# RWKV time mixing multiplied by a top-1 expert feed-forward, with residual

A Trainium2 kernel in raw Bass, and a series of changes to it. Each change is traced through the code, then its result is given.

The kernel normalises 4096 tokens, stores the rows to `xn_rows`, and projects shifted mixes of them to `kT`, `vT` and `rT`. A gate picks one of 8 experts per token, and prefix sums sort the tokens into `NS` = 40 slots of 128 rows, handled as 10 turns of `RING` = 4. In each slot the Pool engine gathers rows and later scatters results, the tensor engine runs `layer1` and `layer2`, the scalar engine applies relu and sigmoid, and the vector engine multiplies in `gate_rows` and fills `sel_t[j]`, the 0/1 matrix that selects the expert's three bias rows. The decay scan of `attend` and the output projection of `project` run inside turns 1 to 9. All engines are ordered by counting semaphores such as `g_ready`, `layer1_in` and `hid_ready`, with thresholds computed from the turn `i` and the slot `j`.

## The inputs

The reference program's inputs, by name, type and shape:

~~~text
L0_attn_x: float32 [2, 2048, 128]
L0_attn_time_decay: float32 [16, 1]
L0_attn_time_first: float32 [16, 1]
L0_attn_time_mix: float32 [1, 1, 128]
L0_attn_Wk: float32 [128, 128]
L0_attn_Wv: float32 [128, 128]
L0_attn_Wr: float32 [128, 128]
L0_attn_Wo: float32 [128, 128]
L0_ffn_Wg: float32 [128, 8]
L0_ffn_bg: float32 [8]
L0_ffn_W1: float32 [8, 128, 512]
L0_ffn_b1: float32 [8, 512]
L0_ffn_W2: float32 [8, 512, 128]
L0_ffn_b2: float32 [8, 128]
~~~

## The kernel

This version passes the check below.

~~~python
from contextlib import ExitStack
import concourse.bass as bass
from concourse import mybir
F32 = mybir.dt.float32
BF16 = mybir.dt.bfloat16
F16 = mybir.dt.float16
I32 = mybir.dt.int32
ALU = mybir.AluOpType
ACT = mybir.ActivationFunctionType
AX = mybir.AxisListType
P = 128
BATCH, T = 2, 2048
TOK = BATCH * T
NT = TOK // P
BLK = 512
TPB = BLK // P
NB = TOK // BLK
NBB = NB // BATCH
HEADS = 16
HEAD = P // HEADS
E = 8
HID = 512
HC = HID // P
RING = 4
NS = -(-(NT + E - 1) // RING) * RING
TURNS = NS // RING
SPARE = NS * P
STAT = 6
LN_EPS = 1e-5
K_EPS = 1e-16
K_CLAMP = 60.0
TAYLOR = 9
SMALL_DECAY = 0.5
BR = 3 * E
class Steps:
    def __init__(self, eng, sem):
        self.eng, self.sem, self.n = eng, sem, 0
    def link(self, ins):
        ins.then_inc(self.sem, 1)
        self.n = self.n + 1
        self.eng.wait_ge(self.sem, self.n)
def mixture_kernel(nc, x, time_decay, time_first, time_mix, Wk, Wv, Wr, Wo, Wg, bg, W1, b1, W2, b2, out):
    ctx = ExitStack()
    with ctx:
        def sb(name, shape, dt=F32):
            return ctx.enter_context(nc.sbuf_tensor(name, shape, dt))
        def bank(name):
            return ctx.enter_context(nc.psum_tensor(name, [P, BLK], F32))
        def sem(name):
            return ctx.enter_context(nc.semaphore(name))
        xn_rows = nc.dram_tensor("xn_rows", [TOK, P], F32).ap()
        g_rows = nc.dram_tensor("g_rows", [TOK + SPARE, P], F32).ap()
        x_sb = sb("x_sb", [P, NT, P])
        xn_sb = sb("xn_sb", [P, NT, P])
        s_sb = xn_sb
        xnT = sb("xnT", [P, BATCH, T + 1])
        xmT = sb("xmT", [P, TOK])
        kT = sb("kT", [P, TOK])
        vT = sb("vT", [P, TOK])
        rT = sb("rT", [P, TOK])
        g_sb = kT[:, :].rearrange("p (n d) -> p n d", d=P)
        w1 = sb("w1", [P, E, HID])
        w2 = sb("w2", [P, E * HC, P])
        wnat = sb("wnat", [P, 4, P])
        wT = sb("wT", [P, 4, P])
        wg = sb("wg", [P, E])
        bgb = sb("bgb", [P, E])
        bias_nat = sb("bias_nat", [P, (E * HID + E * P) // P])
        bias_r = sb("bias_r", [P, 2, (E * HID + E * P) // P])
        bias_part = sb("bias_part", [P, 3, (E * HID + E * P) // P], BF16)
        bias_mat = sb("bias_mat", [BR, HID + P], BF16)
        tmix = sb("tmix", [P, 1])
        omt = sb("omt", [P, 1])
        tdec = sb("tdec", [P, 1])
        tfir = sb("tfir", [P, 1])
        dec = sb("dec", [P, 1])
        small = sb("small", [P, 1])
        large = sb("large", [P, 1])
        ydec = sb("ydec", [P, 1])
        minus_over_n = sb("minus_over_n", [P, TAYLOR])
        ytab = sb("ytab", [P, TAYLOR])
        ser = sb("ser", [P, 1])
        a_exp = sb("a_exp", [P, 1])
        a = sb("a", [P, 1])
        ef = sb("ef", [P, 1])
        ident = sb("ident", [P, P])
        upper = sb("upper", [P, P], BF16)
        ones = sb("ones", [P, P], BF16)
        keep = sb("keep", [P, NB])
        stats = sb("stats", [P, NT, STAT])
        msum = sb("msum", [P, NT])
        mdif = sb("mdif", [P, NT])
        var = sb("var", [P, NT])
        std = sb("std", [P, NT])
        rstd = sb("rstd", [P, NT])
        newt = sb("newt", [P, NT])
        nbias = sb("nbias", [P, NT])
        logit = sb("logit", [P, NT, E])
        lmax = sb("lmax", [P, NT])
        first = sb("first", [P, E])
        wsel = sb("wsel", [P, NT, E])
        wmax = sb("wmax", [P, NT])
        oh = sb("oh", [P, E, NT], BF16)
        going = sb("going", [P, E, NT])
        tot = sb("tot", [P, E, NT])
        incl = sb("incl", [P, E, NT])
        excl = sb("excl", [P, E, NT])
        cnt_i = sb("cnt_i", [P, 2, E], I32)
        tiles_f = sb("tiles_f", [P, E])
        one8 = sb("one8", [P, E])
        end_t = sb("end_t", [P, E])
        base_s = sb("base_s", [P, E])
        posw = sb("posw", [P, E, NT])
        pos = sb("pos", [P, NT])
        pos_i = sb("pos_i", [P, 3, NT], I32)
        hi_f = sb("hi_f", [P, NT])
        lo_f = sb("lo_f", [P, NT])
        iota_s = sb("iota_s", [P, NS])
        padrow = sb("padrow", [P, NS])
        iota_h = sb("iota_h", [P, P], F16)
        tokc = sb("tokc", [P, NT])
        ohlo = sb("ohlo", [P, NT, P], F16)
        ohhi = sb("ohhi", [P, 2, NT, NS], F16)
        inv = sb("inv", [P, 2, NS])
        gidx_f = sb("gidx_f", [P, NS])
        pad_f = sb("pad_f", [P, 2, NS])
        gidx = sb("gidx", [P, NS], I32)
        sidx = sb("sidx", [P, NS], I32)
        ecmp = sb("ecmp", [P, NS, E])
        esum = sb("esum", [P, NS])
        etab = sb("etab", [P, NS], I32)
        row_i = sb("row_i", [BR, 2], I32)
        row_e = sb("row_e", [BR, 1])
        sel = sb("sel", [BR, NS], BF16)
        gi = sb("gi", [P, RING], I32)
        si = sb("si", [P, RING], I32)
        xg = [sb(f"xg{j}", [P, P]) for j in range(RING)]
        xgT = [sb(f"xgT{j}", [P, P]) for j in range(2)]
        sel_t = [sb(f"sel_t{j}", [BR, P], BF16) for j in range(RING)]
        w1e = [sb(f"w1e{j}", [P, HID]) for j in range(2)]
        w2e = [sb(f"w2e{j}", [P, HID]) for j in range(2)]
        sgm = [sb(f"sgm{j}", [P, P]) for j in range(2)]
        gout = [sb(f"gout{j}", [P, P]) for j in range(RING)]
        zk = sb("zk", [P, BLK + 1])
        zkv = sb("zkv", [P, BLK + 1])
        ohhi_f = ohhi[:, :, :, :].rearrange("p a n s -> p (a n s)").bitcast(F32)
        hidT = [ohhi_f[:, m * HID:(m + 1) * HID] for m in range(2)]
        rw = sb("rw", [P, BLK])
        ohlo_f = ohlo[:, :, :].rearrange("p n s -> p (n s)").bitcast(F32)
        den, rden, num, signum = (ohlo_f[:, m * BLK:(m + 1) * BLK] for m in range(4))
        psX, psH0, psH1, psT0, psT1, psY, psS, psG = [bank(f"ps{i}") for i in range(8)]
        psH, psT = [psH0, psH1], [psT0, psT1]
        psXg, psYe = [psX, psT0], [psY, psT1]
        ld_x = [sem("ld_x0"), sem("ld_x1")]
        ld_proj = sem("ld_proj")
        ld_small = sem("ld_small")
        ld_w1 = sem("ld_w1")
        ld_w2 = sem("ld_w2")
        bias_rows_in = sem("bias_rows_in")
        consts = sem("consts")
        pool_step = sem("pool_step")
        dve_step = sem("dve_step")
        act_step = sem("act_step")
        bias_split = sem("bias_split")
        dec_ready = sem("dec_ready")
        omt_ready = sem("omt_ready")
        wT_ps = sem("wT_ps")
        wT_ready = sem("wT_ready")
        var_ready = sem("var_ready")
        std_ready = sem("std_ready")
        ln_ready = sem("ln_ready")
        xn_pool = sem("xn_pool")
        xn_dve = sem("xn_dve")
        xn_stored = sem("xn_stored")
        xnT_ps = sem("xnT_ps")
        xnT_ready = sem("xnT_ready")
        mixed_a = sem("mixed_a")
        xm_ready = sem("xm_ready")
        gates = sem("gates")
        oh_ready = sem("oh_ready")
        prefix_ready = sem("prefix_ready")
        onehots = sem("onehots")
        inv_ps = sem("inv_ps")
        idx_ready = sem("idx_ready")
        experts_ready = sem("experts_ready")
        kvr_ps = [sem("k_ps"), sem("v_ps"), sem("r_ps")]
        kvr_out = [sem("k_out"), sem("v_out"), sem("r_out")]
        gidx_staged = sem("gidx_staged")
        sidx_staged = sem("sidx_staged")
        gathered = [sem(f"gathered{j}") for j in range(RING)]
        scattered = [sem(f"scattered{j}") for j in range(RING)]
        xgT_ps = sem("xgT_ps")
        layer1_in = sem("layer1_in")
        hid_ps = sem("hid_ps")
        hid_ready = sem("hid_ready")
        sel_ready = sem("sel_ready")
        y_ps = sem("y_ps")
        sgm_ready = sem("sgm_ready")
        g_ready = sem("g_ready")
        sig_ready = sem("sig_ready")
        k_capped = sem("k_capped")
        k_ready = sem("k_ready")
        den_ready = sem("den_ready")
        den_eps = sem("den_eps")
        rw_ready = sem("rw_ready")
        s_ps = sem("s_ps")
        s_ready = sem("s_ready")
        g_loaded = [sem("g_loaded0"), sem("g_loaded1")]
        prod_ready = sem("prod_ready")
        out_pool = sem("out_pool")
        out_dve = sem("out_dve")
        stored = sem("stored")
        NCONST = 15
        x_v = x.rearrange("b (n p) d -> p (b n) d", p=P)
        out_v = out.rearrange("b (n p) d -> p (b n) d", p=P)
        xn_v = xn_rows.rearrange("(n p) d -> p n d", p=P)
        g_v = g_rows[0:TOK, :].rearrange("(n p) d -> p n d", p=P)
        HALF = NT // 2
        block = ctx.enter_context(nc.Block())
        @block.sync
        def _(sp):
            for b in range(BATCH):
                sp.dma_start(x_sb[:, b * HALF:(b + 1) * HALF, :],
                             x_v[:, b * HALF:(b + 1) * HALF, :]).then_inc(ld_x[b], 16)
            sp.wait_ge(ld_small, 16 * 7)
            sp.wait_ge(ld_proj, 16 * 4)
            sp.dma_start(w1[:, :, :], W1.rearrange("e d h -> d e h")).then_inc(ld_w1, 16)
            sp.dma_start(w2[:, :, :], W2.rearrange("e (c p) d -> p (e c) d", p=P)).then_inc(ld_w2, 16)
            sp.wait_ge(bias_split, 1)
            n1 = E * HID // P
            for j in range(3):
                rows = bias_mat[j * E:(j + 1) * E, :]
                sp.dma_start(rows[:, 0:HID].rearrange("e (p c) -> e p c", c=n1),
                             bias_part[:, j, 0:n1]).then_inc(bias_rows_in, 16)
                sp.dma_start(rows[:, HID:].rearrange("e (p c) -> e p c", c=E),
                             bias_part[:, j, n1:]).then_inc(bias_rows_in, 16)
            for b in range(BATCH):
                sp.wait_ge(xn_pool, NBB * (b + 1))
                sp.wait_ge(xn_dve, NBB * (b + 1))
                sp.dma_start(xn_v[:, b * HALF:(b + 1) * HALF, :],
                             xn_sb[:, b * HALF:(b + 1) * HALF, :]).then_inc(xn_stored, 16)
            for j in range(RING):
                sp.wait_ge(scattered[j], 16 * TURNS)
            sp.wait_ge(rw_ready, NB)
            for b in range(BATCH):
                sp.dma_start(g_sb[:, b * HALF:(b + 1) * HALF, :],
                             g_v[:, b * HALF:(b + 1) * HALF, :]).then_inc(g_loaded[b], 16)
            for c in range(NB):
                if c % 2:
                    sp.wait_ge(out_pool, c // 2 + 1)
                else:
                    sp.wait_ge(out_dve, c // 2 + 1)
                sp.dma_start(out_v[:, c * TPB:(c + 1) * TPB, :],
                             g_sb[:, c * TPB:(c + 1) * TPB, :]).then_inc(stored, 16)
            sp.wait_ge(stored, 16 * NB)
        @block.gpsimd
        def _(pool):
            g = nc.gpsimd
            step = Steps(pool, pool_step)
            step.link(g.memset(ident[:, :], 0.0))
            g.affine_select(out=ident[:, :], in_=ident[:, :], compare_op=ALU.not_equal, fill=1.0, base=0,
                            pattern=[[-1, P]], channel_multiplier=1).then_inc(consts, 1)
            step.link(g.memset(upper[:, :], 1.0))
            g.affine_select(out=upper[:, :], in_=upper[:, :], compare_op=ALU.is_gt, fill=0.0, base=0,
                            pattern=[[1, P]], channel_multiplier=-1).then_inc(consts, 1)
            g.memset(ones[:, :], 1.0).then_inc(consts, 1)
            step.link(g.memset(keep[:, :], 1.0))
            g.memset(keep[:, :].rearrange("p (b k) -> p b k", b=BATCH)[:, :, 0], 0.0).then_inc(consts, 1)
            step.link(g.memset(going[:, :, :], 1.0))
            g.memset(going[:, :, 0], 0.0).then_inc(consts, 1)
            g.memset(one8[:, :], 1.0).then_inc(consts, 1)
            g.memset(xnT[:, :, 0], 0.0).then_inc(consts, 1)
            for n in range(1, TAYLOR + 1):
                last = g.memset(minus_over_n[:, n - 1:n], -1.0 / n)
            last.then_inc(consts, 1)
            g.iota(first[:, :], pattern=[[-1, E]], base=E, channel_multiplier=0,
                   allow_small_or_imprecise_dtypes=True).then_inc(consts, 1)
            g.iota(iota_h[:, :], pattern=[[1, P]], base=0, channel_multiplier=0,
                   allow_small_or_imprecise_dtypes=True).then_inc(consts, 1)
            g.iota(iota_s[:, :], pattern=[[1, NS]], base=0, channel_multiplier=0,
                   allow_small_or_imprecise_dtypes=True).then_inc(consts, 1)
            g.iota(tokc[:, :], pattern=[[P, NT]], base=-TOK // 2, channel_multiplier=1,
                   allow_small_or_imprecise_dtypes=True).then_inc(consts, 1)
            g.iota(padrow[:, :], pattern=[[P, NS]], base=TOK, channel_multiplier=1,
                   allow_small_or_imprecise_dtypes=True).then_inc(consts, 1)
            g.iota(row_i[:, 0:1], pattern=[[0, 1]], base=0, channel_multiplier=1).then_inc(consts, 1)
            g.memset(zk[:, :], 0.0)
            g.memset(zkv[:, :], 0.0).then_inc(consts, 1)
            pool.wait_ge(ln_ready, 1)
            for k in range(NB):
                for j in range(2):
                    n = k * TPB + j
                    last = g.tensor_scalar(xn_sb[:, n, :], x_sb[:, n, :], rstd[:, n:n + 1], nbias[:, n:n + 1],
                                           ALU.mult, ALU.add)
                last.then_inc(xn_pool, 1)
            def counted(count):
                return count if isinstance(count, int) else pool.compute_val(count)
            def stage_gather(i, j):
                pool.wait_ge(xgT_ps, i * RING + (j + 2))
                g.tensor_copy(gi[:, j:j + 2], gidx[:, bass.ds((i + 1) * RING + j, 2)]).then_inc(gidx_staged, 1)
            def gather(i, j):
                staged = counted(i * 2 + (j // 2 + 1))
                pool.wait_ge(xn_stored, 16 * BATCH)
                pool.wait_ge(gidx_staged, staged)
                g.indirect_dma_start(xg[j][:, :], None, xn_rows,
                                     bass.IndirectOffsetOnAxis(gi[:, j:j + 1], 0)).then_inc(gathered[j], 16)
            def stage_scatter(i, j):
                if not isinstance(i, int) or i:
                    pool.wait_ge(scattered[j], i * 16)
                    pool.wait_ge(scattered[j + 1], i * 16)
                g.tensor_copy(si[:, j:j + 2], sidx[:, bass.ds(i * RING + j, 2)]).then_inc(sidx_staged, 1)
            def scatter(i, j):
                gated = counted(i * RING + (j + 1))
                staged = counted(i * 2 + (j // 2 + 1))
                pool.wait_ge(idx_ready, 1)
                pool.wait_ge(g_ready, gated)
                pool.wait_ge(sidx_staged, staged)
                g.indirect_dma_start(g_rows, bass.IndirectOffsetOnAxis(si[:, j:j + 1], 0), gout[j][:, :],
                                     None).then_inc(scattered[j], 16)
            pool.wait_ge(idx_ready, 1)
            pool.wait_ge(xn_stored, 16 * BATCH)
            g.tensor_copy(gi[:, :], gidx[:, 0:RING]).then_inc(pool_step, 1)
            pool.wait_ge(pool_step, step.n + 1)
            for j in range(RING):
                g.indirect_dma_start(xg[j][:, :], None, xn_rows,
                                     bass.IndirectOffsetOnAxis(gi[:, j:j + 1], 0)).then_inc(gathered[j], 16)
            def turn(i, first=False, last=False):
                for j in range(RING):
                    if j % 2 == 0:
                        if not last:
                            stage_gather(i, j)
                        if j == 2:
                            stage_scatter(i, 0)
                        elif not first:
                            stage_scatter(i - 1, 2)
                    if not last:
                        gather(i, j)
                    if j >= 2:
                        scatter(i, j - 2)
                    elif not first:
                        scatter(i - 1, j + 2)
            turn(0, first=True)
            turn(1)
            with pool.Fori(2, TURNS - 1) as i:
                turn(i)
            turn(TURNS - 1, last=True)
            stage_scatter(TURNS - 1, 2)
            for j in range(2, RING):
                scatter(TURNS - 1, j)
            for c in range(1, NB, 2):
                pool.wait_ge(prod_ready, c + 1)
                g.tensor_tensor(g_sb[:, c * TPB:(c + 1) * TPB, :], g_sb[:, c * TPB:(c + 1) * TPB, :],
                                x_sb[:, c * TPB:(c + 1) * TPB, :], ALU.add).then_inc(out_pool, 1)
        @block.vector
        def _(dve):
            v = nc.vector
            step = Steps(dve, dve_step)
            for b in range(BATCH):
                dve.wait_ge(ld_x[b], 16)
                for n in range(b * HALF, (b + 1) * HALF):
                    last = v.bn_stats(stats[:, n, :], x_sb[:, n, :])
            step.link(last)
            dve.wait_ge(ld_small, 16 * 7)
            dve.wait_ge(consts, NCONST)
            v.tensor_scalar(omt[:, :], tmix[:, :], -1.0, 1.0, ALU.mult, ALU.add).then_inc(omt_ready, 1)
            step.link(v.tensor_copy(bias_part[:, 0, :], bias_nat[:, :]))
            step.link(v.tensor_tensor(bias_r[:, 0, :], bias_nat[:, :], bias_part[:, 0, :], ALU.subtract))
            step.link(v.tensor_copy(bias_part[:, 1, :], bias_r[:, 0, :]))
            step.link(v.tensor_tensor(bias_r[:, 1, :], bias_r[:, 0, :], bias_part[:, 1, :], ALU.subtract))
            v.tensor_copy(bias_part[:, 2, :], bias_r[:, 1, :]).then_inc(bias_split, 1)
            dve.wait_ge(dec_ready, 1)
            step.link(v.tensor_scalar(ydec[:, :], dec[:, :], SMALL_DECAY, None, ALU.min))
            v.tensor_scalar(small[:, :], dec[:, :], SMALL_DECAY, None, ALU.is_le)
            step.link(v.tensor_scalar(ytab[:, :], minus_over_n[:, :], ydec[:, 0:1], None, ALU.mult))
            v.tensor_scalar(large[:, :], small[:, :], -1.0, 1.0, ALU.mult, ALU.add)
            step.link(v.tensor_scalar(ser[:, :], ytab[:, TAYLOR - 1:TAYLOR], 1.0, None, ALU.add))
            for n in range(TAYLOR - 1, 0, -1):
                step.link(v.tensor_scalar(ser[:, :], ser[:, :], ytab[:, n - 1:n], 1.0, ALU.mult, ALU.add))
            step.link(v.tensor_tensor(ser[:, :], ser[:, :], small[:, :], ALU.mult))
            step.link(v.scalar_tensor_tensor(out=a[:, :], in0=a_exp[:, :], scalar=large[:, 0:1],
                                             in1=ser[:, :], op0=ALU.mult, op1=ALU.add))
            v.tensor_tensor(msum[:, :], stats[:, :, 1], stats[:, :, 4], ALU.add)
            step.link(v.tensor_tensor(mdif[:, :], stats[:, :, 1], stats[:, :, 4], ALU.subtract))
            v.tensor_tensor(var[:, :], stats[:, :, 2], stats[:, :, 5], ALU.add)
            step.link(v.scalar_tensor_tensor(out=newt[:, :], in0=mdif[:, :], scalar=0.25, in1=mdif[:, :],
                                             op0=ALU.mult, op1=ALU.mult))
            step.link(v.scalar_tensor_tensor(out=var[:, :], in0=var[:, :], scalar=1.0 / P, in1=newt[:, :],
                                             op0=ALU.mult, op1=ALU.add))
            ins = v.tensor_scalar(var[:, :], var[:, :], LN_EPS, None, ALU.add)
            ins.then_inc(var_ready, 1)
            dve.wait_ge(var_ready, 1)
            dve.wait_ge(std_ready, 1)
            step.link(v.reciprocal(rstd[:, :], std[:, :]))
            step.link(v.tensor_tensor(newt[:, :], rstd[:, :], rstd[:, :], ALU.mult))
            step.link(v.tensor_tensor(newt[:, :], newt[:, :], var[:, :], ALU.mult))
            step.link(v.tensor_scalar(newt[:, :], newt[:, :], -0.5, 1.5, ALU.mult, ALU.add))
            step.link(v.tensor_tensor(rstd[:, :], rstd[:, :], newt[:, :], ALU.mult))
            ins = v.scalar_tensor_tensor(out=nbias[:, :], in0=msum[:, :], scalar=-0.5, in1=rstd[:, :],
                                         op0=ALU.mult, op1=ALU.mult)
            ins.then_inc(ln_ready, 1)
            dve.wait_ge(ln_ready, 1)
            def mix_shifted(k):
                dve.wait_ge(mixed_a, k + 1)
                b, c = divmod(k, NBB)
                if c:
                    dve.wait_ge(xnT_ready, k + 1)
                v.scalar_tensor_tensor(out=xmT[:, k * BLK:(k + 1) * BLK], in0=xnT[:, b, c * BLK:(c + 1) * BLK],
                                       scalar=omt[:, 0:1], in1=xmT[:, k * BLK:(k + 1) * BLK],
                                       op0=ALU.mult, op1=ALU.add).then_inc(xm_ready, 1)
            for k in range(NB):
                for j in range(2, TPB):
                    n = k * TPB + j
                    last = v.tensor_scalar(xn_sb[:, n, :], x_sb[:, n, :], rstd[:, n:n + 1], nbias[:, n:n + 1],
                                           ALU.mult, ALU.add)
                last.then_inc(xn_dve, 1)
                if k >= 2:
                    if k == 2:
                        dve.wait_ge(omt_ready, 1)
                    mix_shifted(k - 2)
            mix_shifted(NB - 2)
            mix_shifted(NB - 1)
            dve.wait_ge(gates, NB)
            gate_ps = psG[:, 0:NT * E].rearrange("p (n e) -> p n e", e=E)
            step.link(v.tensor_tensor(logit[:, :, :], gate_ps, bgb[:, :].unsqueeze(1).to_broadcast([P, NT, E]),
                                      ALU.add))
            step.link(v.tensor_reduce(lmax[:, :], logit[:, :, :], AX.X, ALU.max))
            step.link(v.tensor_tensor(wsel[:, :, :], logit[:, :, :],
                                      lmax[:, :].unsqueeze(2).to_broadcast([P, NT, E]), ALU.is_equal))
            step.link(v.tensor_tensor(wsel[:, :, :], wsel[:, :, :],
                                      first[:, :].unsqueeze(1).to_broadcast([P, NT, E]), ALU.mult))
            step.link(v.tensor_reduce(wmax[:, :], wsel[:, :, :], AX.X, ALU.max))
            ins = v.tensor_tensor(oh[:, :, :].rearrange("p e n -> p n e"), wsel[:, :, :],
                                  wmax[:, :].unsqueeze(2).to_broadcast([P, NT, E]), ALU.is_equal)
            ins.then_inc(oh_ready, 1)
            dve.wait_ge(oh_ready, 1)
            dve.wait_ge(prefix_ready, 1)
            EN = E * NT
            flat = lambda t: t[:, :, :].rearrange("p e n -> p (e n)")
            step.link(v.tensor_copy(flat(tot), psS[:, EN:2 * EN]))
            step.link(v.tensor_tensor_scan(flat(incl), flat(going), flat(tot), 0.0, ALU.mult, ALU.add))
            v.tensor_tensor(flat(excl), flat(incl), flat(tot), ALU.subtract)
            step.link(v.tensor_scalar(cnt_i[:, 0, :], incl[:, :, NT - 1], float(P - 1), None, ALU.add))
            step.link(v.tensor_scalar(cnt_i[:, 1, :], cnt_i[:, 0, :], 7, None, ALU.logical_shift_right))
            step.link(v.tensor_copy(tiles_f[:, :], cnt_i[:, 1, :]))
            step.link(v.tensor_tensor_scan(end_t[:, :], one8[:, :], tiles_f[:, :], 0.0, ALU.mult, ALU.add))
            step.link(v.tensor_tensor(base_s[:, :], end_t[:, :], tiles_f[:, :], ALU.subtract))
            step.link(v.tensor_scalar(base_s[:, :], base_s[:, :], float(P), None, ALU.mult))
            step.link(v.tensor_tensor(flat(posw), psS[:, 0:EN], flat(excl), ALU.add))
            step.link(v.tensor_tensor(posw[:, :, :], posw[:, :, :],
                                      base_s[:, :].unsqueeze(2).to_broadcast([P, E, NT]), ALU.add))
            step.link(v.tensor_tensor(posw[:, :, :], posw[:, :, :], oh[:, :, :], ALU.mult))
            step.link(v.tensor_reduce(pos[:, :], posw[:, :, :].rearrange("p e n -> p n e"), AX.X, ALU.add))
            step.link(v.tensor_copy(pos_i[:, 0, :], pos[:, :]))
            v.tensor_scalar(pos_i[:, 1, :], pos_i[:, 0, :], 7, None, ALU.logical_shift_right)
            step.link(v.tensor_scalar(pos_i[:, 2, :], pos_i[:, 0, :], P - 1, None, ALU.bitwise_and))
            v.tensor_copy(hi_f[:, :], pos_i[:, 1, :])
            step.link(v.tensor_copy(lo_f[:, :], pos_i[:, 2, :]))
            step.link(v.tensor_tensor(ohhi[:, 1, :, :], iota_s[:, :].unsqueeze(1).to_broadcast([P, NT, NS]),
                                      hi_f[:, :].unsqueeze(2).to_broadcast([P, NT, NS]), ALU.is_equal))
            v.tensor_tensor(ohhi[:, 0, :, :], ohhi[:, 1, :, :],
                            tokc[:, :].unsqueeze(2).to_broadcast([P, NT, NS]), ALU.mult)
            for n in range(NT):
                last = v.tensor_scalar(ohlo[:, n, :], iota_h[:, :], lo_f[:, n:n + 1], None, ALU.is_equal)
            last.then_inc(onehots, 1)
            step.link(v.tensor_tensor(ecmp[:, :, :], iota_s[:, :].unsqueeze(2).to_broadcast([P, NS, E]),
                                      end_t[:, :].unsqueeze(1).to_broadcast([P, NS, E]), ALU.is_ge))
            step.link(v.tensor_reduce(esum[:, :], ecmp[:, :, :], AX.X, ALU.add))
            step.link(v.tensor_scalar(row_i[:, 1:2], row_i[:, 0:1], E - 1, None, ALU.bitwise_and))
            step.link(v.tensor_copy(row_e[:, :], row_i[:, 1:2]))
            v.tensor_scalar(sel[:, :], esum[0:BR, :], float(E - 1), row_e[:, 0:1], ALU.min, ALU.is_equal)
            v.tensor_scalar(etab[:, :], esum[:, :], float(E - 1), None, ALU.min).then_inc(experts_ready, 1)
            def cap_keys(b):
                dve.wait_ge(kvr_out[0], NBB * (b + 1))
                v.tensor_scalar(kT[:, b * T:(b + 1) * T], kT[:, b * T:(b + 1) * T], K_CLAMP, None,
                                ALU.min).then_inc(k_capped, 1)
            cap_keys(0)
            dve.wait_ge(inv_ps, 1)
            step.link(v.tensor_copy(inv[:, :, :].rearrange("p a s -> p (a s)"), psG[:, 0:2 * NS]))
            step.link(v.scalar_tensor_tensor(out=gidx_f[:, :], in0=inv[:, 1, :], scalar=float(TOK // 2),
                                             in1=inv[:, 0, :], op0=ALU.mult, op1=ALU.add))
            v.tensor_copy(gidx[:, :], gidx_f[:, :])
            step.link(v.tensor_tensor(pad_f[:, 0, :], inv[:, 1, :], padrow[:, :], ALU.mult))
            step.link(v.tensor_tensor(pad_f[:, 1, :], padrow[:, :], pad_f[:, 0, :], ALU.subtract))
            v.tensor_tensor(sidx[:, :], pad_f[:, 1, :], gidx_f[:, :], ALU.add).then_inc(idx_ready, 1)
            cap_keys(1)
            def gate_rows(i, j, reused):
                dve.wait_ge(sgm_ready, i * RING + (j + 1))
                if reused:
                    dve.wait_ge(scattered[j], i * 16)
                v.tensor_tensor(gout[j][:, :], psYe[j % 2][:, 0:P], sgm[j % 2][:, :],
                                ALU.mult).then_inc(g_ready, 1)
            def select_expert(i, j):
                return v.tensor_copy(sel_t[j][:, :], sel[:, bass.ds(i * RING + j, 1)].to_broadcast([BR, P]))
            def attend(i, part_no):
                q = i - 1
                here = bass.ds(q * BLK, BLK)
                step.n = step0 + q * LOOP_STEPS + done[0]
                if part_no == 0:
                    v.tensor_scalar(zkv[:, 0:1], zkv[:, BLK:BLK + 1], keep[:, bass.ds(q, 1)], None, ALU.mult)
                    v.tensor_scalar(zk[:, 0:1], zk[:, BLK:BLK + 1], keep[:, bass.ds(q, 1)], None, ALU.mult)
                    step.link(v.tensor_tensor(vT[:, here], kT[:, here], vT[:, here], ALU.mult))
                    step.link(v.tensor_tensor_scan(zk[:, 1:BLK + 1], a[:, 0:1].to_broadcast([P, BLK]),
                                                   kT[:, here], zk[:, 0:1], ALU.mult, ALU.add))
                    v.scalar_tensor_tensor(out=den[:, :], in0=kT[:, here], scalar=ef[:, 0:1],
                                           in1=zk[:, 0:BLK], op0=ALU.mult, op1=ALU.add).then_inc(den_ready, 1)
                    done[0] += 2
                elif part_no == 1:
                    step.link(v.tensor_tensor_scan(zkv[:, 1:BLK + 1], a[:, 0:1].to_broadcast([P, BLK]),
                                                   vT[:, here], zkv[:, 0:1], ALU.mult, ALU.add))
                    step.link(v.scalar_tensor_tensor(out=num[:, :], in0=vT[:, here], scalar=ef[:, 0:1],
                                                     in1=zkv[:, 0:BLK], op0=ALU.mult, op1=ALU.add))
                    dve.wait_ge(sig_ready, i)
                    v.tensor_tensor(signum[:, :], num[:, :], rT[:, here], ALU.mult)
                    done[0] += 2
                else:
                    half = slice((part_no - 2) * BLK // 2, (part_no - 1) * BLK // 2)
                    if part_no == 2:
                        dve.wait_ge(den_eps, i)
                    step.link(v.reciprocal(rden[:, half], den[:, half]))
                    if part_no == 2 and not isinstance(i, int):
                        dve.wait_ge(s_ps, i - 1)
                    last = v.tensor_tensor(rw[:, half], signum[:, half], rden[:, half], ALU.mult)
                    if part_no == 3:
                        last.then_inc(rw_ready, 1)
                    done[0] += 1
            LOOP_STEPS = 6
            done = [0]
            step0 = step.n
            def turn(i, first=False, last=False, attends=False):
                done[0] = 0
                for j in range(RING):
                    if attends:
                        attend(i, j)
                    if j < RING - 2:
                        if not first or j:
                            select_expert(i, j + 2)
                    elif not last:
                        select_expert(i + 1, j - 2)
                    if j:
                        gate_rows(i, j - 1, reused=not first)
                    elif not first:
                        gate_rows(i - 1, RING - 1, reused=not isinstance(i, int) or i > 1)
            select_expert(0, 0)
            select_expert(0, 1)
            select_expert(0, 2).then_inc(sel_ready, 1)
            turn(0, first=True)
            dve.wait_ge(k_ready, BATCH)
            dve.wait_ge(kvr_out[1], NB)
            turn(1, attends=True)
            with dve.Fori(2, TURNS - 1) as i:
                turn(i, attends=True)
            turn(TURNS - 1, last=True)
            gate_rows(TURNS - 1, RING - 1, reused=True)
            dve.wait_ge(s_ready, NB)
            for c in range(NB):
                if c % NBB == 0:
                    dve.wait_ge(g_loaded[c // NBB], 16)
                cols = slice(c * TPB, (c + 1) * TPB)
                v.tensor_tensor(g_sb[:, cols, :], g_sb[:, cols, :], s_sb[:, cols, :],
                                ALU.mult).then_inc(prod_ready, 1)
                if c % 2 == 0:
                    dve.wait_ge(prod_ready, c + 1)
                    v.tensor_tensor(g_sb[:, cols, :], g_sb[:, cols, :], x_sb[:, cols, :],
                                    ALU.add).then_inc(out_dve, 1)
        @block.scalar
        def _(act):
            s = nc.scalar
            act.dma_start(tmix[:, :], time_mix.rearrange("a b d -> d (a b)")).then_inc(ld_small, 16)
            act.dma_start(bgb[:, :], bg.rearrange("(o e) -> o e", o=1).to_broadcast([P, E])).then_inc(ld_small, 16)
            act.dma_start(wg[:, :], Wg).then_inc(ld_small, 16)
            act.dma_start(bias_nat[:, 0:E * HID // P],
                          b1.rearrange("e h -> (e h)").rearrange("(p c) -> p c", p=P)).then_inc(ld_small, 16)
            act.dma_start(bias_nat[:, E * HID // P:],
                          b2.rearrange("e h -> (e h)").rearrange("(p c) -> p c", p=P)).then_inc(ld_small, 16)
            act.dma_start(tdec[:, :], time_decay.to_broadcast([HEADS, HEAD])).then_inc(ld_small, 16)
            act.dma_start(tfir[:, :], time_first.to_broadcast([HEADS, HEAD])).then_inc(ld_small, 16)
            for t, w in enumerate((Wk, Wv, Wr, Wo)):
                act.dma_start(wnat[:, t, :], w).then_inc(ld_proj, 16)
            act.wait_ge(ld_small, 16 * 7)
            s.activation(dec[:, :], tdec[:, :], ACT.Exp).then_inc(act_step, 1)
            s.activation(ef[:, :], tfir[:, :], ACT.Exp)
            act.wait_ge(act_step, 1)
            s.activation(a_exp[:, :], dec[:, :], ACT.Exp, scale=-1.0).then_inc(dec_ready, 1)
            act.wait_ge(wT_ps, 1)
            s.copy(wT[:, :, :].rearrange("p t d -> p (t d)"), psX[:, :]).then_inc(wT_ready, 1)
            act.wait_ge(var_ready, 1)
            s.activation(std[:, :], var[:, :], ACT.Sqrt).then_inc(std_ready, 1)
            for k in range(NB):
                b, c = divmod(k, NBB)
                act.wait_ge(xnT_ps, k + 1)
                s.copy(xnT[:, b, 1 + c * BLK:1 + (c + 1) * BLK], psT[k % 2][:, :]).then_inc(xnT_ready, 1)
                s.mul(xmT[:, k * BLK:(k + 1) * BLK], psT[k % 2][:, :], tmix[:, 0:1]).then_inc(mixed_a, 1)
            def kvr(k):
                here = bass.ds(k * BLK, BLK)
                for t, (dst, ps) in enumerate(((kT, psH0), (vT, psH1), (rT, psY))):
                    act.wait_ge(kvr_ps[t], k + 1)
                    s.copy(dst[:, here], ps[:, :]).then_inc(kvr_out[t], 1)
            with act.Fori(0, NB) as k:
                kvr(k)
            def exp_k(b):
                act.wait_ge(k_capped, b + 1)
                s.activation(kT[:, b * T:(b + 1) * T], kT[:, b * T:(b + 1) * T], ACT.Exp).then_inc(k_ready, 1)
            def expert(i, j):
                return act.value_load(etab[0:1, bass.ds(i * RING + j, 1)], min_val=0, max_val=E - 1)
            def copy_w1(i, j):
                e = expert(i, j)
                s.copy(w1e[j % 2][:, :], w1[:, bass.ds(e, 1), :].rearrange("p o h -> p (o h)"))
            def copy_xgT(i, j):
                act.wait_ge(xgT_ps, i * RING + (j + 1))
                s.copy(xgT[j % 2][:, :], psXg[j % 2][:, 0:P]).then_inc(layer1_in, 1)
            def copy_w2(i, j):
                e = expert(i, j)
                s.copy(w2e[j % 2][:, :], w2[:, bass.ds(e * HC, HC), :].rearrange("p c d -> p (c d)"))
            def relu(i, j):
                act.wait_ge(hid_ps, i * RING + (j + 1))
                s.activation(hidT[j % 2][:, :], psH[j % 2][:, :], ACT.Relu).then_inc(hid_ready, 1)
            def sigmoid_y(i, j):
                act.wait_ge(y_ps, i * RING + (j + 1))
                if not isinstance(i, int) or i * RING + j >= 2:
                    act.wait_ge(g_ready, i * RING + (j - 1))
                s.activation(sgm[j % 2][:, :], psYe[j % 2][:, 0:P], ACT.Sigmoid).then_inc(sgm_ready, 1)
            def copy_s(i):
                act.wait_ge(s_ps, i - 1)
                s.copy(s_sb[:, bass.ds((i - 2) * TPB, TPB), :], psS[:, :].rearrange("p (n d) -> p n d", d=P)
                       ).then_inc(s_ready, 1)
            def turn(i, first=False, last=False, attends=False, projects=False):
                for j in range(RING):
                    if j < RING - 1:
                        copy_xgT(i, j + 1)
                    elif not last:
                        copy_xgT(i + 1, 0)
                    relu(i, j)
                    if j < RING - 2:
                        copy_w1(i, j + 2)
                    elif not last:
                        copy_w1(i + 1, j - 2)
                    if attends and j == 0:
                        here = bass.ds((i - 1) * BLK, BLK)
                        s.activation(rT[:, here], rT[:, here], ACT.Sigmoid).then_inc(sig_ready, 1)
                    if attends and j == 1:
                        act.wait_ge(den_ready, i)
                        s.activation(den[:, :], den[:, :], ACT.Copy, bias=K_EPS).then_inc(den_eps, 1)
                    if projects and j == 2:
                        copy_s(i)
                    if j:
                        sigmoid_y(i, j - 1)
                    elif not first:
                        sigmoid_y(i - 1, RING - 1)
                    if j < RING - 1:
                        copy_w2(i, j + 1)
                    elif not last:
                        copy_w2(i + 1, 0)
            act.wait_ge(experts_ready, 1)
            act.wait_ge(ld_w1, 16)
            exp_k(0)
            act.wait_ge(inv_ps, 1)
            copy_w1(0, 0)
            copy_xgT(0, 0)
            copy_w1(0, 1)
            act.wait_ge(ld_w2, 16)
            copy_w2(0, 0)
            exp_k(1)
            turn(0, first=True)
            act.wait_ge(kvr_out[2], NB)
            act.wait_ge(xn_stored, 16 * BATCH)
            turn(1, attends=True)
            with act.Fori(2, TURNS - 1) as i:
                turn(i, attends=True, projects=True)
            turn(TURNS - 1, last=True, projects=True)
            sigmoid_y(TURNS - 1, RING - 1)
        @block.tensor
        def _(pe):
            t = nc.tensor
            pe.wait_ge(consts, NCONST)
            pe.wait_ge(ld_proj, 16 * 4)
            for m in range(4):
                last = t.transpose(psX[:, m * P:(m + 1) * P], wnat[:, m, :], ident[:, :])
            last.then_inc(wT_ps, 1)
            def logits(k):
                b, c = divmod(k, NBB)
                pe.wait_ge(xnT_ready, k + 1)
                for j in range(TPB):
                    n = k * TPB + j
                    c0 = 1 + c * BLK + j * P
                    last = t.matmul(psG[:, n * E:(n + 1) * E], xnT[:, b, c0:c0 + P], wg[:, :],
                                    start=True, stop=True)
                last.then_inc(gates, 1)
            for k in range(NB):
                pe.wait_ge(xn_pool, k + 1)
                pe.wait_ge(xn_dve, k + 1)
                if k >= 2:
                    pe.wait_ge(mixed_a, k - 1)
                for j in range(TPB):
                    last = t.transpose(psT[k % 2][:, j * P:(j + 1) * P], xn_sb[:, k * TPB + j, :], ident[:, :])
                last.then_inc(xnT_ps, 1)
                if k == 1:
                    pe.wait_ge(ld_small, 16 * 7)
                if k:
                    logits(k - 1)
            logits(NB - 1)
            pe.wait_ge(wT_ready, 1)
            def kvr(k, first=False):
                pe.wait_ge(xm_ready, k + 1)
                for m, ps in enumerate((psH0, psH1, psY)):
                    if not first:
                        pe.wait_ge(kvr_out[m], k)
                    t.matmul(ps[:, :], wT[:, m, :], xmT[:, bass.ds(k * BLK, BLK)],
                             start=True, stop=True).then_inc(kvr_ps[m], 1)
            def prefix():
                pe.wait_ge(oh_ready, 1)
                EN = E * NT
                ohf = oh[:, :, :].rearrange("p e n -> p (e n)")
                t.matmul(psS[:, 0:EN], upper[:, :], ohf, start=True, stop=True)
                t.matmul(psS[:, EN:2 * EN], ones[:, :], ohf, start=True, stop=True).then_inc(prefix_ready, 1)
            kvr(0, first=True)
            prefix()
            with pe.Fori(1, NB - 2) as k:
                kvr(k)
            pe.wait_ge(onehots, 1)
            for n in range(NT):
                last = t.matmul(psG[:, 0:2 * NS].rearrange("p (a s) -> p a s", a=2), ohlo[:, n, :],
                                ohhi[:, :, n, :], start=(n == 0), stop=(n == NT - 1))
            last.then_inc(inv_ps, 1)
            for k in range(NB - 2, NB):
                kvr(k)
            def transpose_rows(i, j):
                pe.wait_ge(gathered[j], (i + 1) * 16)
                t.transpose(psXg[j % 2][:, 0:P], xg[j][:, :], ident[:, :]).then_inc(xgT_ps, 1)
            def layer1(i, j):
                if isinstance(i, int) and i * RING + j < 3:
                    pe.wait_ge(sel_ready, 1)
                else:
                    pe.wait_ge(g_ready, i * RING + (j - 2) if j >= 2 else (i - 1) * RING + (j + 2))
                pe.wait_ge(layer1_in, i * RING + (j + 1))
                for c in range(HC):
                    cols = slice(c * P, (c + 1) * P)
                    t.matmul(psH[j % 2][:, cols], bias_mat[:, cols], sel_t[j][:, :], start=True, stop=False)
                    last = t.matmul(psH[j % 2][:, cols], w1e[j % 2][:, cols], xgT[j % 2][:, :],
                                    start=False, stop=True)
                last.then_inc(hid_ps, 1)
            def layer2(i, j):
                pe.wait_ge(hid_ready, i * RING + (j + 1))
                for c in range(HC):
                    cols = slice(c * P, (c + 1) * P)
                    t.matmul(psYe[j % 2][:, 0:P], hidT[j % 2][:, cols], w2e[j % 2][:, cols],
                             start=(c == 0), stop=False)
                t.matmul(psYe[j % 2][:, 0:P], sel_t[j][:, :], bias_mat[:, HID:],
                         start=False, stop=True).then_inc(y_ps, 1)
            def project(i):
                pe.wait_ge(rw_ready, i - 1)
                if not isinstance(i, int) or i > 2:
                    pe.wait_ge(s_ready, i - 2)
                for j in range(TPB):
                    last = t.matmul(psS[:, j * P:(j + 1) * P], rw[:, j * P:(j + 1) * P], wT[:, 3, :],
                                    start=True, stop=True)
                last.then_inc(s_ps, 1)
            def turn(i, first=False, last=False, projects=False):
                for j in range(RING):
                    if j < RING - 1:
                        transpose_rows(i, j + 1)
                    elif not last:
                        transpose_rows(i + 1, 0)
                    layer1(i, j)
                    if j:
                        layer2(i, j - 1)
                    elif not first:
                        layer2(i - 1, RING - 1)
                    if projects and j == 1:
                        project(i)
            pe.wait_ge(bias_rows_in, 16 * 6)
            for m in range(3):
                pe.wait_ge(kvr_out[m], NB)
            transpose_rows(0, 0)
            turn(0, first=True)
            turn(1)
            turn(2, projects=True)
            with pe.Fori(3, TURNS - 1) as i:
                turn(i, projects=True)
            turn(TURNS - 1, last=True, projects=True)
            pe.wait_ge(g_ready, NS - 2)
            layer2(TURNS - 1, RING - 1)
_INS = ['L0_attn_x', 'L0_attn_time_decay', 'L0_attn_time_first', 'L0_attn_time_mix', 'L0_attn_Wk', 'L0_attn_Wv',
        'L0_attn_Wr', 'L0_attn_Wo', 'L0_ffn_Wg', 'L0_ffn_bg', 'L0_ffn_W1', 'L0_ffn_b1', 'L0_ffn_W2', 'L0_ffn_b2']
def kernel(**inputs):
    import numpy as _np
    import concourse.bacc as _bacc
    from concourse import mybir as _mybir
    from concourse.bass_utils import run_bass_kernel_spmd as _run
    nc = _bacc.Bacc("TRN2", target_bir_lowering=False, num_devices=1)
    arrays, args = {}, []
    for name in _INS:
        arr = _np.ascontiguousarray(inputs[name])
        arrays[f"in_{name}"] = arr
        args.append(nc.dram_tensor(f"in_{name}", arr.shape, _mybir.dt.from_np(arr.dtype), kind="ExternalInput").ap())
    args.append(nc.dram_tensor("out_x", (BATCH, T, P), F32, kind="ExternalOutput").ap())
    mixture_kernel(nc, *args)
    r = _run(nc, [arrays], core_ids=[0])
    return r.results[0]["out_x"]
~~~

## The check

Each version is built for the chip and then run in the instruction-level simulator with its race detector on. The run must end, and the outputs must be finite and agree with the reference within bounds. A version can fail by a data race (a PSUM bank conflict among them), a semaphore race, a deadlock, NaN or inf, wrong values, a read of memory that it has not written, or a refusal by the build. The simulator fills memory that was never written with NaN and refuses most reads of bytes that still belong to an earlier tile.

## Change 1, to the kernel above

~~~diff
--- before.py
+++ after.py
@@ -532,8 +532,7 @@
                     if attends:
                         attend(i, j)
                     if j < RING - 2:
-                        if not first or j:
-                            select_expert(i, j + 2)
+                        select_expert(i, j + 2)
                     elif not last:
                         select_expert(i + 1, j - 2)
                     if j:
~~~

Turn 0 on the vector engine now also calls `select_expert(0, 2)` at `j == 0`, although the prologue's call, which increments `sel_ready`, stays in place. Two things are to be checked: whether every write of `sel_t[2]` for turn 0 is ordered before `layer1(0, 2)` reads it, and whether the value written to `sel_t[2]` in turn 0 is the one `layer2(0, 2)` needs.

`select_expert(0, 2).then_inc(sel_ready, 1)` is the last statement before `turn(0, first=True)`. At `j == 0` of that turn `attends` is False, so the new `select_expert(0, 2)` is the next vector instruction, and both write all of `sel_t[2]`. The engine's last wait on its own work is the `step.link` on `pad_f[:, 1, :]`, ahead of all three prologue copies; `cap_keys(1)` waits on `kvr_out[0]`, which the scalar engine raises. The Trainium skill's VectorE page says the drain between two ops is no data-visibility fence, so the second write is unordered against the first. It is unordered against the read in `layer1(0, 2)` too, since `sel_ready` reaches 1 with the first write. The write pair is met first: that read still needs `layer1_in` at 3.

Both copies take `sel[:, 2]`, the column of slot 2, and `select_expert(1, 2)` follows `gate_rows(0, 2)`, hence `layer2(0, 2)`. The value is right, and a chip would hold the same bytes. The race detector judges order, and the two writes have none.

Verdict: it fails with a data race.

Result: the version failed with a data race.

~~~text
RaceCondition: Single-core race (core 0)
WRITE(sel_t2) without proper synchronization with prior op WRITE(sel_t2) which is DVE instruction #164, but this WRITE is only synchronized with DVE instructions through #159.
Prior Instruction I-670 : DVE TensorCopy out=[dt.bfloat16@sel_t2_set:[[128, 24], [1, 128]]] in=[dt.bfloat16@sel_set+2:[[40, 24], [0, 128]]]  update:S[sel_ready]++1
Current Instruction I-671 : DVE TensorCopy out=[dt.bfloat16@sel_t2_set:[[128, 24], [1, 128]]] in=[dt.bfloat16@sel_set+2:[[40, 24], [0, 128]]] 
~~~

## Change 2, to the kernel above

~~~diff
--- before.py
+++ after.py
@@ -541,8 +541,7 @@
                     elif not first:
                         gate_rows(i - 1, RING - 1, reused=not isinstance(i, int) or i > 1)
             select_expert(0, 0)
-            select_expert(0, 1)
-            select_expert(0, 2).then_inc(sel_ready, 1)
+            select_expert(0, 1).then_inc(sel_ready, 2)
             turn(0, first=True)
             dve.wait_ge(k_ready, BATCH)
             dve.wait_ge(kvr_out[1], NB)
~~~

The prologue's `select_expert(0, 2)` is dropped, and `select_expert(0, 1)` now increments `sel_ready`, by 2 instead of 1. Two things are to be checked: whether the wait of `layer1` on `sel_ready` is met only after `sel_t[0]` and `sel_t[1]` are written, and whether some call writes `sel_t[2]` for turn 0 before `layer1(0, 2)` reads it.

In the prologue `select_expert(0, 0)` writes `sel_t[0]` and `select_expert(0, 1).then_inc(sel_ready, 2)` writes `sel_t[1]`. For slots 0, 1 and 2 `layer1` executes `pe.wait_ge(sel_ready, 1)`, and the only increment takes the count from 0 to 2 when the second copy completes. The Trainium skill's PSUM page calls the VectorE queue strict FIFO, so the first copy stands ahead of it. The wait covers `sel_t[0]` and `sel_t[1]`.

In `turn(0, first=True)` the guard `if not first or j:` is False at `j == 0`, so that turn writes `sel_t[3]`, `sel_t[0]` and `sel_t[1]`. The first call that writes `sel_t[2]` is `select_expert(1, 2)` in `turn(1, attends=True)`. It stands behind `gate_rows(0, 2)`, which waits for `sgm_ready` at 3; that needs `y_ps` at 3, which `layer2(0, 2)` raises after `layer1(0, 2)`.

So `layer1(0, 2)` passes its `sel_ready` wait with 2 against 1 and multiplies `bias_mat` by a `sel_t[2]` that no instruction has yet written.

Verdict: it reads memory that it has not written, or goes out of bounds.

Result: the version read memory that it had not written, or went out of bounds.

~~~text
RuntimeError: Attempt to read data for sbuf tensor sel_t2 (id: 96) accessed memory that's uninitialized
~~~

## Change 3, to the kernel above

~~~diff
--- before.py
+++ after.py
@@ -294,7 +294,7 @@
                                            ALU.mult, ALU.add)
                 last.then_inc(xn_pool, 1)
             def counted(count):
-                return count if isinstance(count, int) else pool.compute_val(count)
+                return count if isinstance(count, int) else pool.snap(count)
             def stage_gather(i, j):
                 pool.wait_ge(xgT_ps, i * RING + (j + 2))
                 g.tensor_copy(gi[:, j:j + 2], gidx[:, bass.ds((i + 1) * RING + j, 2)]).then_inc(gidx_staged, 1)
@@ -777,7 +777,6 @@
             with pe.Fori(3, TURNS - 1) as i:
                 turn(i, projects=True)
             turn(TURNS - 1, last=True, projects=True)
-            pe.wait_ge(g_ready, NS - 2)
             layer2(TURNS - 1, RING - 1)
 _INS = ['L0_attn_x', 'L0_attn_time_decay', 'L0_attn_time_first', 'L0_attn_time_mix', 'L0_attn_Wk', 'L0_attn_Wv',
         'L0_attn_Wr', 'L0_attn_Wo', 'L0_ffn_Wg', 'L0_ffn_bg', 'L0_ffn_W1', 'L0_ffn_b1', 'L0_ffn_W2', 'L0_ffn_b2']
~~~

`counted` now calls `pool.snap` in place of `pool.compute_val`, and the tensor engine's wait on `g_ready` before the final `layer2` is removed. Two things are to be checked: whether `pool.snap` yields the current turn's threshold for the waits in `gather` and `scatter`, and whether `gate_rows(TURNS - 1, 1)` has finished reading `psT1` before `layer2(TURNS - 1, RING - 1)` writes it.

`counted` returns plain integers unchanged, so turns 0, 1 and 9 are untouched. Inside `pool.Fori(2, TURNS - 1)` the call stands in the loop body, ahead of the waits in `gather` and `scatter`, so each trip takes its own register-held count. The thresholds stay those of the current turn.

`psYe` is `[psY, psT1]`, so slots 1 and 3 of a turn share `psT1`. `gate_rows(9, 1)` reads the result of `layer2(9, 1)` there and raises `g_ready` to 38. In the last turn the tensor engine's highest wait on that semaphore is in `layer1(9, 3)`: 9 * 4 + 1 = 37, which covers `gate_rows(9, 0)`. The final `layer2(9, 3)` itself waits only for `hid_ready` at 40. On the scalar engine `relu(9, 3)` follows `sigmoid_y(9, 1)`, whose wait is `g_ready` at 36, so that path brings no more.

Inside the turns `layer2` of a slot follows the next slot's `layer1`, whose wait covers this read; the last slot has no successor. A tensor-engine write and a vector read of one bank are therefore unordered, which the Trainium skill's PSUM page describes as a collision.

Verdict: it fails with a data race.

Result: the version failed with a data race.

~~~text
PsumBankConflict: PSUM bank conflict (core 0): PE WRITE(ps4) and the earlier DVE READ(ps4) both use PSUM bank 4, partitions 0-31, and nothing orders them: the earlier instruction is DVE instruction #335 and engine PE is only synchronized with DVE instructions through #334. Two engines may not access one 2048-byte PSUM bank within the same 32-partition quadrant at the same time, reads included and whether or not their bytes overlap (here partitions 0-127 on DVE and 0-127 on PE): the bank is one single-ported RAM per partition and the hardware does not arbitrate. On trn2 the NEFF runs to completion and NRT reports TRAINIUM_NC_ERROR_TYPE_PSUM_COLLISION (NRT_EXEC_COMPLETED_WITH_ERR, code 1004), a colliding read can return corrupted data and a colliding Activation or DVE write is mostly dropped; measured for every pairing of a PE write, an Activation read or write and a DVE read or write in one block, clean across quadrants and across banks. Order the two with a semaphore wait, or put them on different banks. (neuron-cc's scheduler fences such pairs, in a pass concourse does not run; Tile serializes the accesses to each PSUM bank.)
[cut]
~~~

## Change 4, to the kernel above

~~~diff
--- before.py
+++ after.py
@@ -299,7 +299,7 @@
                 pool.wait_ge(xgT_ps, i * RING + (j + 2))
                 g.tensor_copy(gi[:, j:j + 2], gidx[:, bass.ds((i + 1) * RING + j, 2)]).then_inc(gidx_staged, 1)
             def gather(i, j):
-                staged = counted(i * 2 + (j // 2 + 1))
+                staged = i * 2 + (j // 2 + 1)
                 pool.wait_ge(xn_stored, 16 * BATCH)
                 pool.wait_ge(gidx_staged, staged)
                 g.indirect_dma_start(xg[j][:, :], None, xn_rows,
~~~

In `gather`, the threshold `staged` is passed to `pool.wait_ge` as the plain expression instead of going through `counted`. Two things are to be checked: whether `pool.wait_ge` evaluates an expression of the `Fori` index to the current turn's value, and whether the wait on `gidx_staged` still holds each indirect DMA until `stage_gather` has written its column of `gi`.

Inside `pool.Fori(2, TURNS - 1)` the body already hands expressions of the index straight to waits: `stage_gather` has `pool.wait_ge(xgT_ps, i * RING + (j + 2))` and `stage_scatter` has `pool.wait_ge(scattered[j], i * 16)`. The new `staged` is the same kind of object, `i * 2 + (j // 2 + 1)`, and is lowered to register operations where the wait stands in the body. Each of the seven trips therefore compares with its own count. In turns 0 and 1 `i` is an integer, which `counted` returned unchanged.

Only `stage_gather` increments `gidx_staged`, twice in a turn, at `j` 0 and 2; the first fill of `gi` raises `pool_step` instead. At trip `i` = 2 the two earlier turns have added 4. `stage_gather(2, 0)` writes columns 0 and 1 and makes 5, the threshold of `gather(2, 0)` and `gather(2, 1)`. `stage_gather(2, 2)` writes columns 2 and 3 and makes 6, the threshold of the other two. Each threshold equals the count that its own copy's completion produces, so no indirect DMA is issued on an unwritten column.

Verdict: it passes the check.

Result: the version passed the check.

## Change 5, on top of change 4

~~~diff
--- before.py
+++ after.py
@@ -293,8 +293,6 @@
                     last = g.tensor_scalar(xn_sb[:, n, :], x_sb[:, n, :], rstd[:, n:n + 1], nbias[:, n:n + 1],
                                            ALU.mult, ALU.add)
                 last.then_inc(xn_pool, 1)
-            def counted(count):
-                return count if isinstance(count, int) else pool.compute_val(count)
             def stage_gather(i, j):
                 pool.wait_ge(xgT_ps, i * RING + (j + 2))
                 g.tensor_copy(gi[:, j:j + 2], gidx[:, bass.ds((i + 1) * RING + j, 2)]).then_inc(gidx_staged, 1)
@@ -310,8 +308,8 @@
                     pool.wait_ge(scattered[j + 1], i * 16)
                 g.tensor_copy(si[:, j:j + 2], sidx[:, bass.ds(i * RING + j, 2)]).then_inc(sidx_staged, 1)
             def scatter(i, j):
-                gated = counted(i * RING + (j + 1))
-                staged = counted(i * 2 + (j // 2 + 1))
+                gated = i * RING + (j + 1)
+                staged = i * 2 + (j // 2 + 1)
                 pool.wait_ge(idx_ready, 1)
                 pool.wait_ge(g_ready, gated)
                 pool.wait_ge(sidx_staged, staged)
@@ -532,8 +530,7 @@
                     if attends:
                         attend(i, j)
                     if j < RING - 2:
-                        if not first or j:
-                            select_expert(i, j + 2)
+                        select_expert(i, j + 2)
                     elif not last:
                         select_expert(i + 1, j - 2)
                     if j:
@@ -541,8 +538,7 @@
                     elif not first:
                         gate_rows(i - 1, RING - 1, reused=not isinstance(i, int) or i > 1)
             select_expert(0, 0)
-            select_expert(0, 1)
-            select_expert(0, 2).then_inc(sel_ready, 1)
+            select_expert(0, 1).then_inc(sel_ready, 2)
             turn(0, first=True)
             dve.wait_ge(k_ready, BATCH)
             dve.wait_ge(kvr_out[1], NB)
~~~

`counted` is removed so `scatter` waits on plain expressions, and `select_expert(0, 2)` moves from the prologue into turn 0, with `select_expert(0, 1)` incrementing `sel_ready` by 2. Two things are to be checked: whether the waits in `scatter` on `g_ready` and `sidx_staged` use the current turn's counts, and whether `layer1(0, 2)` is held until `sel_t[2]` is written.

`scatter` now hands `i * RING + (j + 1)` and `i * 2 + (j // 2 + 1)` to `pool.wait_ge` directly, as `stage_scatter` does with `i * 16` in the same loop body. At trip `i` = 2, `scatter(1, 2)` waits for `g_ready` at 7 and `sidx_staged` at 4, and `stage_scatter(1, 2)` makes the fourth increment. These waits use the current counts.

`sel_t[2]` for slot 2 is now written at `j == 0` of `turn(0, first=True)`, after `select_expert(0, 1).then_inc(sel_ready, 2)`, and this copy increments nothing. `layer1(0, 2)` waits for `sel_ready` at 1, which the copy into `sel_t[1]` already meets, and for `layer1_in` at 3. That count comes from `copy_xgT(0, 2)` on the scalar engine, behind `xgT_ps` at 3 and `gathered[2]`. The scalar engine has waited on no `g_ready` by then: `sigmoid_y` waits on it only from slot 2 on.

The next vector increment after the copy is `g_ready` in `gate_rows(0, 0)`, and the tensor engine first waits on that in `layer1(0, 3)`. So the write of `sel_t[2]` and its read in `layer1(0, 2)` are unordered.

Verdict: it fails with a data race.

Result: the version failed with a data race.

~~~text
RaceCondition: Single-core race (core 0)
READ(sel_t2) without proper synchronization with prior op WRITE(sel_t2) which is DVE instruction #164, but this READ is only synchronized with DVE instructions through #163.
Prior Instruction I-670 : DVE TensorCopy out=[dt.bfloat16@sel_t2_set:[[128, 24], [1, 128]]] in=[dt.bfloat16@sel_set+2:[[40, 24], [0, 128]]] 
Current Instruction I-1897 :  PE Matmult wait:S[layer1_in]>=3 out=[dt.float32@ps1_set:[[512, 128], [1, 128]]] in=[dt.bfloat16@sel_t2_set:[[128, 24], [1, 128]], dt.bfloat16@bias_mat_set:[[640, 24], [1, 128]]] start_tensor_calc=True stop_tensor_calc=False tile_size=(32, 128) tile_position=(0, 0) 
~~~
